# A change to a kernel

A Trainium2 kernel in raw Bass. Each change is traced through the code before it is run; then its result is given, and at the end why.

## The inputs

From the reference program:

~~~python
kernel_name = 'mk_macaron_d1_jaxref_r8_05fe4f'
~~~

The reference program's inputs, by name, type and shape:

~~~text
L0_attn_x: float32 [8, 512, 128]
L0_attn_Wq: float32 [128, 128]
L0_attn_Wk: float32 [128, 64]
L0_attn_Wv: float32 [128, 64]
L0_attn_Wo: float32 [128, 128]
L0_attn_head_scales: float32 [8]
L0_attn_head_dirs: float32 [8, 3]
L0_ffn_gate_w: float32 [16, 128]
L0_ffn_w1: float32 [16, 128, 512]
L0_ffn_w2: float32 [16, 512, 128]
~~~

## The kernel

This version passes the check below. Parts that the changes do not touch are left out, as marked.

~~~python
from contextlib import ExitStack
import numpy as np
import concourse.bass as bass
from concourse import mybir
F32 = mybir.dt.float32
BF16 = mybir.dt.bfloat16
I32 = mybir.dt.int32
ALU = mybir.AluOpType
ACT = mybir.ActivationFunctionType
X = mybir.AxisListType.X
P = 128
B, T, D = 8, 512, 128
TOKENS = B * T
TILES = TOKENS // P
TB = T // P
H, KV, HD = 8, 4, 16
G = H // KV
SINKS = 4
E, FF = 16, 512
CAP = 320
# ... lines 21 to 29 left out
MASKED = -1e30
PAYS = 4
RG = P // KV
HEADS = H + KV
SINK_FROM = 2
ST = TB - SINK_FROM
def constants():
# ... lines 37 to 39 left out
    def add(name, a):
        a = np.ascontiguousarray(a, np.float32).reshape(P, -1)
        tabs[name] = a
        cols[name] = a.shape[1]
# ... lines 44 to 55 left out
    own_kv = (row // RG == np.arange(KV)[None, :]) & (row % RG < SINKS)
# ... lines 57 to 66 left out
    own = np.where(p[None, :] <= q[:, None], 0.0, MASKED)
# ... lines 68 to 84 left out
class Count:
# ... lines 86 to 92 left out
    def value(self):
        at = self.base + self.local
        return at if self.turn is None else self.turn * self.per + at
# ... lines 96 to 98 left out
class Bank:
    def __init__(self):
        self.last = None
    def take(self, eng, i, sem, reads, wait=lambda eng, s, value: eng.wait_ge(s, value)):
        if self.last is not None:
            s, value, at = self.last
            v = value(at if isinstance(at, int) == isinstance(i, int) else i - 1)
            if not isinstance(v, int) or v > 0:
                wait(eng, s, v)
        self.last = (sem, reads, i)
    def drain(self, eng, i):
        s, value, at = self.last
        eng.wait_ge(s, value(at if isinstance(at, int) else i - 1))
def macaron(nc, x, Wq, Wk, Wv, Wo, head_scales, head_dirs, gate_w, w1, w2, out):
# ... lines 113 to 126 left out
    with ctx:
        def sb(name, shape, dt=F32):
            return ctx.enter_context(nc.sbuf_tensor(name, shape, dt))
        def sem(name):
            return ctx.enter_context(nc.semaphore(name))
        cft = sb("cft", [P, cf.shape[1]])
        cht = sb("cht", [P, ch.shape[1]], BF16)
        tab = {k: cft[:, a:b] for k, (a, b) in at.items()}
# ... lines 135 to 150 left out
        stats = sb("stats", [P, TB, 6])
        mv_b = sb("mv", [P, B, TB, 2])
        veps_b = sb("veps", [P, B, TB])
        rstd_b = sb("rstd", [P, B, TB])
        mv, veps, rstd = ([a[:, b] for b in range(B)] for a in (mv_b, veps_b, rstd_b))
        nbias = sb("nbias", [P, TB])
        xn = sb("xn", [P, TB, D])
# ... lines 158 to 160 left out
        lexp = sb("lexp", [P, TB, E])
        lsum = sb("lsum", [P, TB])
        cand = sb("cand", [P, TB, E])
        first = sb("first", [P, TB])
# ... lines 165 to 168 left out
        limit = sb("limit", [P, TB])
# ... lines 170 to 181 left out
        astats = sb("astats", [P, TB, 6])
        amv = sb("amv", [P, TB, 2])
        aveps = sb("aveps", [P, TB])
# ... lines 185 to 205 left out
        vsink = [sb(f"vsink{i}", [P, P]) for i in range(2)]
        probs = [sb(f"probs{i}", [P, KV, 2, G, P]) for i in range(2)]
        ou = sb("ou", [P, G, P])
        rden = sb("rden", [P, G, KV])
        on = sb("on", [P, D])
        oT = sb("oT", [P, P])
        sc = [ctx.enter_context(nc.psum_tensor(f"sc{i}", [P, 2, 512], F32)) for i in range(2)]
# ... lines 213 to 219 stand in the diff
        fresh_out = [sem("fresh_out0"), sem("fresh_out1")]
        x_in = [sem("x_in0"), sem("x_in1")]
        x_copied = sem("x_copied")
        x1_in = sem("x1_in")
        rows_in = sem("rows_in")
# ... lines 225 to 232 left out
        r_var = sem("r_var")
        r_rstd = sem("r_rstd")
        r_shift = sem("r_shift")
        r_xn = sem("r_xn")
        r_turned = sem("r_turned")
        r_xnT = sem("r_xnT")
        r_logits = sem("r_logits")
        r_diff = sem("r_diff")
# ... lines 241 to 246 left out
        scattered = [sem(f"scattered{i}") for i in range(PAYS)]
# ... lines 248 to 257 left out
        a_var = sem("a_var")
        a_rstd = sem("a_rstd")
        a_shift = sem("a_shift")
        a_xn = sem("a_xn")
# ... lines 262 to 268 left out
        a_vs = sem("a_vs")
        a_vsink = sem("a_vsink")
# ... lines 271 to 275 left out
        sink_ready = sem("sink_ready")
        nm_ready = sem("nm_ready")
# ... lines 278 to 283 left out
        st_exp = sem("st_exp")
# ... lines 285 to 291 left out
        x_added = sem("x_added")
        N_WEIGHTS = 8
        def wait(eng, s, value):
            if not isinstance(value, int) or value > 0:
                eng.wait_ge(s, value)
        def wait_apart(eng, s, value):
            if isinstance(value, int):
                return wait(eng, s, value)
            value = eng.to_reg(value)
            eng.wait_ge(tables_in, 48)
            eng.wait_ge(s, value)
        def has(i, n):
            return not isinstance(i, int) or 0 <= i < n
        def sweep(eng, step, start, lo, hi, stop, counts=()):
# ... lines 306 to 315 left out
        def sweep2(eng, step, start, lo, hi, stop, counts=()):
# ... lines 317 to 329 left out
        HALVES = (range(0, TB // 2), range(TB // 2, TB))
        LAST = 2 * B - 1
        def scattered_of(b):
            return scattered[b % PAYS], 16 * TB * ((B + b) // PAYS)
# ... lines 334 to 343 left out
        def sink_tile(b, t):
            return b * ST + t - SINK_FROM
        block = ctx.enter_context(nc.Block())
        @block.sync
        def _(sp):
# ... lines 349 to 408 left out
            for b in range(B):
                wait(sp, x1_in, 16 * b)
                sp.dma_start(xall[:, TB * b:TB * (b + 1), :], x1_b[b]).then_inc(x1_in, 16)
            for a in range(PAIRS):
                sp.dma_start(slots_p[1][a], fresh[:]).then_inc(fresh_out[1], 16)
            for b in range(B):
                sp.wait_ge(x_added, TB * (b + 1))
# ... lines 416 to 420 left out
        def _(pe):
            mm, turn = nc.tensor.matmul, nc.tensor.transpose
            bank4, bank5, bank6, bank7 = Bank(), Bank(), Bank(), Bank()
            def warm(n, into=sc[1][:, 1, :]):
                for _ in range(n):
                    mm(into, identb, cht[:, 0:512], start=True, stop=True)
# ... lines 427 to 441 stand in the diff
            def r_ranks(g, i, g_of, bank, ps, ts=range(TB)):
                n = len(ts)
                pe.wait_ge(r_onehot, g + 1)
                if bank is not None:
                    bank.take(pe, i, r_based, lambda i: g_of(i) + 1)
                mm(ps[:, 0:n * E], tab16["upto"], onehot[:, ts[0]:ts[0] + n].rearrange("p t e -> p (t e)"), start=True, stop=False, skip_group_check=True)
                for t in range(n):
                    last = mm(ps[:, E * (t + 1):E * (n + 1)].rearrange("p (t e) -> p t e", e=E), tab16["ones"],
                              onehot[:, ts[0] + t:ts[0] + t + 1, :].to_broadcast([P, n - t, E]), start=False, stop=(t == n - 1), skip_group_check=True)
                last.then_inc(r_rank, 1)
            def route_step(k):
# ... lines 453 to 459 stand in the diff
                route_step(k)
            def experts(phase):
                g0 = PAIRS * phase
                def turn_in(p):
                    g = p + g0
                    wait(pe, e_rows, (max(g - 2, g0) if isinstance(p, int) else g - 2) * PC)
                    for c in range(PC):
                        pe.wait_ge(e_xn, g * PC + (c + 1))
                        last = turn(b4[:, P * c:P * (c + 1)] if c < 4 else b5[:, 0:P], en[:, c, :], ident)
# ... lines 469 to 530 left out
            def a_turn(bb, b):
                bank6.take(pe, b, a_xnT, lambda b: b + 4)
                for t in range(TB):
                    pe.wait_ge(a_xn, bb * TB + (t + 1))
                    last = turn(b6[:, P * t:P * (t + 1)], an[:, t, :], ident)
                last.then_inc(a_turned, 1)
# ... lines 537 to 555 left out
            def masks(n, t, h, maxed):
# ... lines 557 to 559 left out
                for jj in range(2):
                    bank = sc[h][:, jj, :].rearrange("p (b g q) -> p b g q", b=2, g=G)
                    mm(bank[:, lo:], identb, table[:, lo:].unsqueeze(2).to_broadcast([P, 2 - lo, G, P]),
                       start=True, stop=False, skip_group_check=True)
            def score(t, j, g):
                lo = 0 if t else P
                rows_j = slice(RG * j, RG * (j + 1))
                bank = sc[j // 2][:, j % 2, :].rearrange("p (g k) -> p g k", g=G)
# ... lines 568 to 570 left out
            def turned_score(t, j, kb):
                rows_j = slice(RG * j, RG * (j + 1))
                bank = sc[j // 2][:, j % 2, :].rearrange("p (b g q) -> p b g q", b=2, g=G)
                return mm(bank[:, kb], qkT[rows_j, t - 1 + kb, G * P:], qnT[t % 2][rows_j], start=False, stop=(kb == 1), skip_group_check=True)
            def both_scores(c, tc, k, t, h):
# ... lines 576 to 579 left out
                if fresh_half:
# ... lines 581 to 583 left out
                    wait(pe, st_exp, c * 2 - 3 + h)
                for i in range(2):
                    for jj in range(2):
                        if fresh_half:
                            last_s = score(tc, 2 * h + jj, i)
                            if i and jj:
                                last_s.then_inc(s_ready, 1)
                    for jj in range(2):
                        if old_half and (i or t):
# ... lines 593 to 601 stand in the diff
                last.then_inc(sink_ready, 1)
            def turned_sinks(k, t, b):
# ... lines 604 to 613 stand in the diff
                wait(pe, u_copied, n)
                wait(pe, o_normed, n)
                pe.wait_ge(st_exp, n * 2 + 2)
                first = 0 if t else 1
                for kb in range(first, 2):
                    for j in range(KV):
                        last = mm(b5[2 * HD * j:2 * HD * (j + 1), 0:G * P], vaug[:, t - 1 + kb, j, :],
                                  probs[t % 2][:, j, kb].rearrange("p g q -> p (g q)"),
                                  start=(kb == first), stop=(t < SINK_FROM and kb == 1), skip_group_check=True)
                if t < SINK_FROM:
                    last.then_inc(pv_ready, 1)
            def sink_product(t, bb):
                pe.wait_ge(ps_exp, sink_tile(bb, t) + 1)
                pe.wait_ge(a_vsink, bb + 1)
                mm(b5[:, 0:G * P], vsink[bb % 2][:, :], psT[t % 2][:, :], start=False, stop=True, skip_group_check=True).then_inc(pv_ready, 1)
# ... lines 629 to 633 left out
            def turn_out(n, b, d, t=0):
                pe.wait_ge(o_normed, n + 1)
                if t >= SINK_FROM:
                    pe.wait_ge(o_copied, n)
                else:
                    bank4.take(pe, b, o_copied, lambda b: b * TB + d + 1)
                turn(b4[:, 3 * P:4 * P], on[:, :], ident).then_inc(o_turned, 1)
            def project(n, b, d):
                pe.wait_ge(o_copied, n + 1)
                bank7.take(pe, b, x_added, lambda b: b * TB + d + 1)
                mm(b7[:, 0:D], oT[:, :], wo[:, :], start=True, stop=True).then_inc(wo_ready, 1)
# ... lines 645 to 651 stand in the diff
                    if has(k, TILES):
                        turn_qn(k, t, b)
                    if has(f, TILES):
# ... lines 655 to 666 stand in the diff
                    if has(f, TILES):
# ... lines 668 to 712 stand in the diff
            pe.wait_ge(st_exp, 2 * TILES)
            pe.wait_ge(u_copied, TILES)
            bank4.drain(pe, 0)
            bank6.drain(pe, 0)
            bank7.drain(pe, 0)
            experts(1)
        @block.scalar
        def _(act):
            act.wait_ge(gw_turned, 1)
            nc.scalar.copy(gwT[:, :], b6[:, 0:E]).then_inc(gw_copied, 1)
            def normalise(n0, dst, r, nb, done, which=range(TB)):
                for t in which:
                    nc.scalar.activation(dst[:, t, :], tiles(n0 + t, 1).rearrange("p a d -> p (a d)"), ACT.Identity,
                                         scale=r[:, t:t + 1], bias=nb[:, t:t + 1]).then_inc(done, 1)
            def r_norm_wait(g):
                wait_apart(act, r_turned, min(g, LAST))
                wait_apart(act, r_shift, g + 1)
            def r_copy(g, ps=b4, ts=range(TB)):
                act.wait_ge(r_turned, g + 1)
                wait(act, r_logits, min(g, LAST))
                nc.scalar.copy(xnT[:, ts[0]:ts[-1] + 1].rearrange("p t c -> p (t c)"), ps[:, P * ts[0]:P * (ts[-1] + 1)]).then_inc(r_xnT, 1)
            def r_exps(g, ts=range(TB)):
                act.wait_ge(r_diff, g + 1)
                some = slice(ts[0], ts[-1] + 1)
                nc.scalar.activation(lexp[:, some].rearrange("p t e -> p (t e)"), ldiff[:, some].rearrange("p t e -> p (t e)"), ACT.Exp).then_inc(r_exp, 1)
            def r_pay(b, ts=range(TB)):
                act.wait_ge(*scattered_of(b))
                nc.scalar.copy(pay[b % PAYS][:, ts[0]:ts[-1] + 1, 0:D], tiles(b * TB + ts[0], len(ts))).then_inc(r_payx, 1)
            def route_step(k):
# ... lines 742 to 745 left out
                if has(k, B):
                    r_exps(k)
                    act.wait_ge(x_in[k % 2], 16 * (k // 2 + 1))
                    wait(act, scattered[k % PAYS], 16 * TB * (k // PAYS))
# ... lines 750 to 781 left out
            def qkv_copy(bb, half):
                act.wait_ge(a_qkv, bb * 2 + half + 1)
                wait(act, a_roped, bb * 2)
                ps = b6[:, :].rearrange("p (u h d) -> p u h d", u=2, d=HD)
                nc.scalar.copy(qkv[:, 2 * half:2 * half + 2], ps[:, :, 0:H + KV])
                nc.scalar.copy(vall[:, bass.ds(bb * TB + 2 * half, 2)].rearrange("p u k d -> p u (k d)"),
                               b6[:, :].rearrange("p (u c) -> p u c", u=2)[:, :, D + KV * HD:]).then_inc(a_qkv_copied, 1)
            def sums_copy(f):
                act.wait_ge(pv_ready, f + 1)
                wait(act, u_turned, f)
                nc.scalar.copy(ou[:].rearrange("p g q -> p (g q)"), b5[:, 0:G * P]).then_inc(u_copied, 1)
            def out_copy(f):
                act.wait_ge(o_turned, f + 1)
                wait(act, wo_ready, f)
                nc.scalar.copy(oT[:, :], b4[:, 3 * P:4 * P]).then_inc(o_copied, 1)
            def qk_copy(d, td):
                act.wait_ge(qk_turned, d + 1)
                nc.scalar.copy(qkT[:, td, :], b4[:, 0:3 * P]).then_inc(qk_copied, 1)
            def qn_copy(k, t):
                act.wait_ge(qn_turned, k + 1)
                nc.scalar.copy(qnT[t % 2][:].rearrange("p g q -> p (g q)"), b6[:, 0:G * P]).then_inc(qn_copied, 1)
            def exps(k, t, h):
                act.wait_ge(st_ready, k * 2 + h + 1)
                wait(act, pv_ready, k - 1)
                if t:
                    nc.scalar.activation(probs[t % 2][:, 2 * h:2 * h + 2].rearrange("p j b g q -> p j (b g q)"),
                                         sc[h][:], ACT.Exp).then_inc(st_exp, 1)
                else:
                    nc.scalar.activation(probs[0][:, 2 * h:2 * h + 2, 1].rearrange("p j g q -> p j (g q)"),
                                         sc[h][:, :, G * P:2 * G * P], ACT.Exp).then_inc(st_exp, 1)
            def sink_exps(k, t, b):
                act.wait_ge(ps_ready, sink_tile(b, t) + 1)
                wait(act, pv_ready, k - 1)
                nc.scalar.activation(psT[t % 2][:, :], b4[:, 0:G * P], ACT.Exp).then_inc(ps_exp, 1)
            def anT_copy(bb):
                act.wait_ge(a_turned, bb + 1)
                wait(act, a_qkv, bb * 2)
                nc.scalar.copy(anT[:].rearrange("p t c -> p (t c)"), b6[:, :]).then_inc(a_xnT, 1)
            def step(b):
                for t in range(TB):
                    k = b * TB + t
                    d, e, f = k + 2, k - 1, k - 2
                    td, te = (t + 2) % TB, (t - 1) % TB
# ... lines 825 to 831 stand in the diff
                        qn_copy(k, t)
                    if has(d, TILES):
                        qk_copy(d, td)
                    if t == 1 and has(b + 3, B) and b > -2:
                        a_norm_wait(b + 3)
                        normalise((b + 3) * TB, an, arstd, anbias, a_xn, (0, 1))
                    if t == 3 and has(b - 1, B):
                        r_norm_wait(b - 1 + B)
# ... lines 840 to 845 stand in the diff
                        sink_exps(k, t, b)
                    if t == 2 and has(b + 3, B):
                        anT_copy(b + 3)
                    if t < 2 and has(b + 2, B):
                        qkv_copy(b + 2, t)
                    if t == 1 and has(b + 3, B):
                        if b <= -2:
# ... lines 853 to 876 stand in the diff
                normalise((B - 1) * TB, xn, rstd[1], nbias, r_xn, HALVES[1])
                r_copy(LAST + 1, turned, HALVES[1])
                r_exps(LAST + 1, HALVES[1])
                r_pay(B - 1, HALVES[1])
# ... lines 881 to 885 left out
        def _(dve):
            v = nc.vector
            chain = Count(vec_chain)
            def link(ins, wait=wait):
                ins.then_inc(vec_chain, 1)
                wait(dve, vec_chain, chain.up())
            def mark(ins):
                ins.then_inc(vec_chain, 1)
                return chain.up()
            def need(value):
                wait(dve, vec_chain, value)
# ... lines 897 to 911 stand in the diff
            def r_shift_of(g, s, ts=range(TB)):
                dve.wait_ge(r_rstd, g + 1)
                wait(dve, r_xn, min(g, LAST) * TB)
                shift(mv[s], rstd[s], nbias, r_shift, ts)
            def r_route(g, s, n, before, ps, ts=range(TB)):
                n_ts, some = len(ts), slice(ts[0], ts[-1] + 1)
                logits = ps[:, ts[0] * E:(ts[-1] + 1) * E].rearrange("p (t e) -> p t e", e=E)
                dve.wait_ge(r_logits, g + 1)
                largest = mark(v.tensor_reduce(lmax[:, some], logits, X, ALU.max))
                need(largest)
                v.tensor_tensor(ldiff[:, some], logits, lmax[:, some].unsqueeze(2).to_broadcast([P, n_ts, E]), ALU.subtract).then_inc(r_diff, 1)
                dve.wait_ge(r_diff, g + 1)
                candidates = mark(v.scalar_tensor_tensor(cand[:, some], ldiff[:, some], 0.0, tab["descend"].unsqueeze(1).to_broadcast([P, n_ts, E]), ALU.is_equal, ALU.mult))
                need(candidates)
                chosen = mark(v.tensor_reduce(first[:, some], cand[:, some], X, ALU.max))
                need(chosen)
                v.tensor_tensor(onehot[:, some], cand[:, some], first[:, some].unsqueeze(2).to_broadcast([P, n_ts, E]), ALU.is_equal).then_inc(r_onehot, 1)
                wait(dve, scattered[s], before)
                v.tensor_copy(pay[s][:, some, MEAN], mv[n][:, some, 0])
# ... lines 931 to 949 stand in the diff
                link(v.tensor_tensor(valid[:, some], slot[:, some], limit[:, some], ALU.is_lt))
# ... lines 951 to 959 stand in the diff
            r_means(0)
            dve.wait_ge(tables_in, 48)
            fresh_ranks()
            r_shift_of(0, 0)
            r_means(1)
            r_means(2)
            r_shift_of(1, 1)
# ... lines 967 to 978 left out
            def experts(phase):
                g0 = PAIRS * phase
                def norm(p):
# ... lines 982 to 984 left out
                    for c in range(PC):
                        r = rows[:, bass.ds(p, 1), c, :].rearrange("p a w -> p (a w)")
                        v.tensor_scalar(en[:, c, :], r[:, 0:D], r[:, MEAN:MEAN + 1], r[:, RSTD:RSTD + 1], ALU.subtract, ALU.mult).then_inc(e_xn, 1)
                def copy_in(p):
# ... lines 989 to 992 left out
                    v.tensor_copy(enT[:, 4, :], b5[:, 0:P]).then_inc(e_xT, 1)
# ... lines 994 to 1015 left out
            def maxima(n, t, h):
# ... lines 1017 to 1021 left out
                for i in range(H // 2):
                    jj, g = i // G, i % G
                    head = KV * g + 2 * h + jj
                    ins = v.tensor_tensor_reduce(junk[:, head, lo:], sc[h][:, jj, 2 * P * g + lo:2 * P * (g + 1)], table[:, lo:],
# ... lines 1026 to 1037 left out
            def sink_keys(b):
                dve.wait_ge(qk_copied, b * TB + 1)
                wait(dve, sink_ready, b * ST)
# ... lines 1041 to 1043 left out
                v.tensor_tensor(ksink[:, :].rearrange("p (j s) -> p j s", s=SINKS), k0,
                                tab["sink_rows"].rearrange("p (j s) -> p j s", s=SINKS), ALU.mult).then_inc(a_ksink, 1)
            def bend(bb):
                dve.wait_ge(a_roped, bb * 2 + 2)
                q3 = qk[bb % 3][:, :, 0:H, 0:3]
                d4 = dirs[:].unsqueeze(1).to_broadcast([P, TB, H, 3])
                link(v.tensor_tensor(dprod[:], q3, d4, ALU.mult))
                link(v.tensor_reduce(dsum[:], dprod[:], X, ALU.add))
                link(v.tensor_tensor(dscaled[:], dsum[:], hs4[:].rearrange("p g j -> p (g j)").unsqueeze(1).to_broadcast([P, TB, H]), ALU.mult))
                link(v.tensor_tensor(dprod[:], dscaled[:].unsqueeze(3).to_broadcast([P, TB, H, 3]), d4, ALU.mult))
                v.tensor_tensor(q3, q3, dprod[:], ALU.add).then_inc(a_bent, 1)
            def add(n):
                dve.wait_ge(wo_ready, n + 1)
                xf = tiles(n, 1).rearrange("p a d -> p (a d)")
                v.tensor_tensor(xf, b7[:, 0:D], xf, ALU.add).then_inc(x_added, 1)
            def output(n):
                dve.wait_ge(u_turned, n + 1)
                o5 = b5[:, G * P:2 * G * P].rearrange("p (g j u d) -> p g j u d", g=G, u=2, d=HD)
                link(v.reciprocal(rden[:], o5[:, :, :, 1, 0]))
                wait(dve, o_turned, n)
                v.tensor_tensor(on[:, :].rearrange("p (j g d) -> p g j d", g=G, d=HD), o5[:, :, :, 0],
                                rden[:].unsqueeze(3).to_broadcast([P, G, KV, HD]), ALU.mult).then_inc(o_normed, 1)
            def r_means_half(h):
                dve.wait_ge(x_added, (B - 1) * TB + HALVES[h][-1] + 1)
                dve.wait_ge(r_xn, LAST * TB)
                means((B - 1) * TB, stats, mv[1], veps[1], r_var, HALVES[h])
            def a_means(bb):
                dve.wait_ge(x1_in, (bb + 1) * 16)
                wait(dve, a_xn, bb * TB)
                means(bb * TB, astats, amv, aveps, a_var)
# ... lines 1074 to 1084 stand in the diff
                        shift(amv, arstd, anbias, a_shift)
                    if has(c, TILES):
                        maxima(c, tc, 0)
                    if t == 3 and b == -2:
                        dve.wait_ge(a_qkv_copied, 2)
                        rotate(v, link, 1, 0)
# ... lines 1091 to 1134 stand in the diff
            for b in range(-3, B):
                step(b)
            closing()
            experts(1)
        @block.gpsimd
        def _(pool):
            gp = nc.gpsimd
            chain = Count(pool_chain)
            def link(ins):
                ins.then_inc(pool_chain, 1)
                pool.wait_ge(pool_chain, chain.up())
# ... lines 1146 to 1153 left out
            def rstds(g, ve, r, var, done):
                pool.wait_ge(var, g + 1)
                gp.tensor_tensor(r[:, :], ve[:, :], nhalf[:, 0], ALU.pow).then_inc(done, 1)
            def rstds_of_two(g):
                pool.wait_ge(r_var, g + 2)
                gp.tensor_tensor(rstd_b[:, g:g + 2], veps_b[:, g:g + 2], nhalf[:], ALU.pow).then_inc(r_rstd, 2)
            def scatter(g, s, phase, which=range(TB)):
                wait_apart(pool, r_slots, g + 1)
                wait_apart(pool, r_payx, g + 1)
                for t in which:
                    gp.indirect_dma_start(out=slots_d[phase], out_offset=bass.IndirectOffsetOnAxis(ap=slot_i[s][:, t:t + 1], axis=0),
                                          in_=pay[s][:, t, :], in_offset=None, bounds_check=E * CAP - 1, oob_is_err=False).then_inc(scattered[s], 16)
# ... lines 1166 to 1215 left out
            def rstds_of_half(h):
                ts = HALVES[h]
# ... lines 1218 to 1249 left out
~~~

## The check

Each version is built for the chip and then run in the instruction-level simulator with its race detector on. The run must end, and the outputs must be finite and agree with the reference within bounds. A version can fail by a data race, a semaphore race, a deadlock, NaN or inf, wrong values, a read of memory that it has not written, or a refusal by the build. The simulator fills memory that was never written with NaN and refuses most reads of bytes that still belong to an earlier tile.

## Change 1, to the kernel above

~~~diff
--- before.py
+++ after.py
@@ -213,7 +213,7 @@
         b4, b5, b6, b7 = (ctx.enter_context(nc.psum_tensor(f"b{i}", [P, 512], F32)) for i in (4, 5, 6, 7))
         hid = [sc[0][:, 0, 0:CAP], sc[0][:, 1, 0:CAP], sc[1][:, 0, 0:CAP], sc[1][:, 1, 0:CAP]]
         yps = [b6[:, 0:CAP], b7[:, 0:CAP]]
-        b7s = b7[:, 2 * D:2 * D + H * SINKS]
+        b7r, b7s, b7v = b7[:, D:2 * D], b7[:, 2 * D:2 * D + H * SINKS], b7[:, 3 * D:4 * D]
         tables_in = sem("tables_in")
         weights_in = sem("weights_in")
         fresh_made = sem("fresh_made")
@@ -427,15 +427,17 @@
             pe.wait_ge(tables_in, 48)
             bank6.take(pe, 0, gw_copied, lambda i: 1)
             turn(b6[:, 0:E], gw[:, :], ident[0:E, 0:E]).then_inc(gw_turned, 1)
+            def beside(eng, s, value):
+                pass
             def r_turn(g, i, g_of, bank, ps, normed, ts=range(TB)):
                 bank.take(pe, i, r_xnT, lambda i: g_of(i) + 1)
                 for t in ts:
                     pe.wait_ge(r_xn, normed + (t + 1))
                     last = turn(ps[:, P * t:P * (t + 1)], xn[:, t, :], ident)
                 last.then_inc(r_turned, 1)
-            def r_logit(g, i, g_of, bank, ps, ts=range(TB)):
+            def r_logit(g, i, g_of, bank, ps, ts=range(TB), free=lambda eng, s, value: eng.wait_ge(s, value)):
                 pe.wait_ge(r_xnT, g + 1)
-                bank.take(pe, i, r_diff, lambda i: g_of(i) + 1)
+                bank.take(pe, i, r_diff, lambda i: g_of(i) + 1, free)
                 for t in ts:
                     last = mm(ps[:, E * t:E * (t + 1)], xnT[:, t, :], gwT[:, :], start=(t == ts[0]), stop=(t == ts[-1]), skip_group_check=True)
                 last.then_inc(r_logits, 1)
@@ -453,7 +455,7 @@
                 if has(k + 1, B):
                     r_turn(k + 1, k, lambda i: i + 1, bank4, b4, (k + 1) * TB)
                 if has(k, B):
-                    r_ranks(k, k, lambda i: i, bank7, b7)
+                    r_ranks(k, k, lambda i: i, bank7, b7r)
                 if has(k + 1, B):
                     r_logit(k + 1, k, lambda i: i + 1, bank5, b5)
             for k in range(-1, B):
@@ -593,9 +595,9 @@
                             last_t = turned_score(t, 2 * (1 - h) + jj, i)
                             if i and jj:
                                 last_t.then_inc(st_ready, 1)
-            def sink_scores(t, b):
+            def sink_scores(t, b, free):
                 pe.wait_ge(a_ksink, b + 1)
-                bank7.take(pe, b, nm_ready, lambda b: b * TB + t + 1)
+                bank7.take(pe, b, nm_ready, lambda b: b * TB + t + 1, free)
                 for g in range(G):
                     last = mm(b7s[:, KV * SINKS * g:KV * SINKS * (g + 1)], qkT[:, t, P * g:P * (g + 1)], ksink[:, :],
                               start=(g == 0), stop=(g == G - 1), skip_group_check=True)
@@ -604,10 +606,10 @@
                 pe.wait_ge(qn_copied, k + 1)
                 bank4.take(pe, b, ps_exp, lambda b: sink_tile(b, t) + 1)
                 mm(b4[:, 0:G * P], ksinkb[:, :, :].rearrange("p j s -> p (j s)"), qnT[t % 2][:].rearrange("p g q -> p (g q)"), start=True, stop=True).then_inc(ps_ready, 1)
-            def sink_values(b):
-                bank7.take(pe, b, a_vsink, lambda b: b + 1)
+            def sink_values(b, free):
+                bank7.take(pe, b, a_vsink, lambda b: b + 1, free)
                 pe.wait_ge(v_copied, b * TB + 1)
-                mm(b7[:, 0:P], tab["repeat"][0:SINKS, :],
+                mm(b7v, tab["repeat"][0:SINKS, :],
                    vaug[0:SINKS, 0].rearrange("p j c -> p (j c)"), start=True, stop=True).then_inc(a_vs, 1)
             def values(n, t):
                 pe.wait_ge(v_copied, n + 1)
@@ -645,7 +647,7 @@
             def step(b):
                 for t in range(TB):
                     k = b * TB + t
-                    c, d, e, f = k + 1, k + 2, k - 1, k - 2
+                    c, d, e, f, o = k + 1, k + 2, k - 1, k - 2, k - 3
                     tc, td, te = (t + 1) % TB, (t + 2) % TB, (t - 1) % TB
                     be, bd = b + (t - 1) // TB, b + (t + 2) // TB
                     both_scores(c, tc, k - 1, te, 0)
@@ -655,12 +657,19 @@
                         turn_sums(f)
                     if has(d, TILES):
                         turn_qk(d, td, bd, b, t + 2)
+                    free = wait
+                    if has(o, TILES):
+                        project(o, b, t - 3)
+                        free = beside
                     if t == 0 and has(b, B):
-                        sink_values(b)
+                        sink_values(b, free)
+                        free = beside
+                    if t == 0 and has(b - 2, B):
+                        r_logit(b - 2 + B, b, lambda i: i - 2 + B, bank7, b7r, free=free)
+                    if t == 1 and has(b - 2, B):
+                        r_ranks(b - 2 + B, b, None, None, b7r)
                     if has(c, TILES) and tc >= SINK_FROM:
-                        sink_scores(tc, b)
-                    if t == 1 and has(b - 2, B):
-                        r_ranks(b - 2 + B, b, None, None, b7)
+                        sink_scores(tc, b, free)
                     both_scores(c, tc, k, t, 1)
                     if has(k, TILES) and t >= SINK_FROM:
                         turned_sinks(k, t, b)
@@ -668,45 +677,48 @@
                         turn_out(f, b, t - 2, t)
                     if has(e, TILES):
                         values(e, te)
-                    if t == 2 and has(b + 3, B):
-                        a_turn(b + 3, b)
-                        if b < -1:
-                            warm(2 if b == -3 else 5)
-                    if t == 0 and has(b - 2, B):
-                        r_logit(b - 2 + B, b, lambda i: i - 2 + B, bank7, b7)
                     if t < 2 and has(b + 2, B):
                         a_project(b + 2, b, t)
                         if t == 1 and b == -2:
                             warm(5)
                     if has(e, TILES) and te >= SINK_FROM:
                         sink_product(te, be)
-                    if has(f, TILES):
-                        project(f, b, t - 2)
+                    if t == 2 and has(b + 3, B):
+                        a_turn(b + 3, b)
+                        if b < -1:
+                            warm(2 if b == -3 else 5)
                     if t == 3 and has(b - 1, B):
-                        r_turn(b - 1 + B, b, lambda i: i - 1 + B, bank4, b4, (b - 1 + B) * TB)
+                        r_turn(b - 1 + B, b, lambda i: i - 1 + B, bank6, b6, (b - 1 + B) * TB)
             def closing():
                 full, late = LAST - 1, (LAST, LAST + 1)
+                turned, logits, ranks = sc[1][:, 0, :], sc[0][:, 0, :], sc[0][:, 1, :]
+                bank_t, bank_l, bank_r = Bank(), Bank(), Bank()
                 both_scores(TILES, 0, TILES - 1, TB - 1, 0)
-                r_logit(full, B, lambda i: full, bank7, b7)
+                project(TILES - 3, B, -3)
                 turn_sums(TILES - 2)
+                pe.wait_ge(st_exp, 2 * TILES - 1)
+                r_logit(full, B, lambda i: full, bank_l, logits)
+                turn_out(TILES - 2, B, -2)
                 values(TILES - 1, TB - 1)
                 sink_product(TB - 1, B - 1)
-                turned, logits, ranks = sc[1][:, 0, :], sc[0][:, 0, :], sc[0][:, 1, :]
-                bank_t, bank_l, bank_r = Bank(), Bank(), Bank()
-                r_ranks(full, B, lambda i: full, bank_r, ranks)
-                turn_out(TILES - 2, B, -2)
-                r_turn(late[0], B, lambda i: late[0], bank_t, turned, LAST * TB, HALVES[0])
                 project(TILES - 2, B, -2)
                 turn_sums(TILES - 1)
+                r_ranks(full, B, lambda i: full, bank_r, ranks)
+                warm(1)
+                turn_out(TILES - 1, B, -1)
+                warm(2)
+                r_turn(late[0], B, lambda i: late[0], bank_t, turned, LAST * TB, HALVES[0])
+                project(TILES - 1, B, -1)
+                warm(1)
                 r_logit(late[0], B, lambda i: late[0], bank_l, logits, HALVES[0])
-                turn_out(TILES - 1, B, -1)
-                project(TILES - 1, B, -1)
+                warm(8)
                 r_ranks(late[0], B, lambda i: late[0], bank_r, ranks, HALVES[0])
-                warm(6, b5[:, :])
                 r_turn(late[1], B, lambda i: late[1], bank_t, turned, LAST * TB, HALVES[1])
-                warm(2, b5[:, :])
+                warm(2)
                 r_logit(late[1], B, lambda i: late[1], bank_l, logits, HALVES[1])
+                warm(8)
                 r_ranks(late[1], B, lambda i: late[1], bank_r, ranks, HALVES[1])
+                warm(16)
             for b in range(-3, B):
                 step(b)
             closing()
@@ -825,7 +837,7 @@
                     if has(f, TILES):
                         sums_copy(f)
                     if t == 0 and has(b - 2, B):
-                        r_copy(b - 2 + B)
+                        r_copy(b - 2 + B, b6)
                     if has(e, TILES):
                         exps(e, te, 1)
                     if has(k, TILES):
@@ -840,6 +852,8 @@
                         normalise((b - 1) * TB, xn, rstd[0], nbias, r_xn, (0, 1))
                     if has(k, TILES):
                         exps(k, t, 0)
+                    if t == 3 and has(b - 1, B):
+                        normalise((b - 1) * TB, xn, rstd[0], nbias, r_xn, (2, 3))
                     if has(f, TILES):
                         out_copy(f)
                     if has(k, TILES) and t >= SINK_FROM:
@@ -853,24 +867,22 @@
                             a_norm_wait(b + 3)
                             normalise((b + 3) * TB, an, arstd, anbias, a_xn, (0, 1))
                         normalise((b + 3) * TB, an, arstd, anbias, a_xn, (2, 3))
-                    if t == 3 and has(b - 1, B):
-                        normalise((b - 1) * TB, xn, rstd[0], nbias, r_xn, (2, 3))
                     if t == 0 and has(b - 2, B):
                         r_exps(b - 2 + B)
                         r_pay(b - 2)
             def closing():
                 turned = sc[1][:, 0, :]
                 sums_copy(TILES - 2)
-                r_copy(LAST - 1)
+                r_copy(LAST - 1, b6)
                 exps(TILES - 1, TB - 1, 1)
+                out_copy(TILES - 2)
                 r_exps(LAST - 1)
+                sums_copy(TILES - 1)
                 r_pay(B - 2)
                 r_norm_wait(LAST)
                 normalise((B - 1) * TB, xn, rstd[1], nbias, r_xn, HALVES[0])
-                out_copy(TILES - 2)
+                out_copy(TILES - 1)
                 r_copy(LAST, turned, HALVES[0])
-                sums_copy(TILES - 1)
-                out_copy(TILES - 1)
                 r_exps(LAST, HALVES[0])
                 r_pay(B - 1, HALVES[0])
                 r_norm_wait(LAST + 1)
@@ -897,15 +909,20 @@
             def fresh_ranks():
                 v.tensor_copy(base[:, :], tab["base"])
                 link(v.tensor_copy(tok_now[:, :], tab["token"]))
-            def means(n0, st, m, ve, done, ts=range(TB)):
-                some = slice(ts[0], ts[-1] + 1)
+            def bn_stats(n0, st, ts):
                 for t in ts:
                     ins = v.bn_stats(st[:, t, :], tiles(n0 + t, 1).rearrange("p a d -> p (a d)"))
-                link(ins, wait_apart)
+                mark(ins)
+            def aggregate(st, m, ve, done, ts=range(TB)):
+                some = slice(ts[0], ts[-1] + 1)
+                need(chain.value())
                 for t in ts:
                     ins = v.bn_aggr(m[:, t, :], st[:, t, :])
                 link(ins)
                 v.tensor_scalar(ve[:, some], m[:, some, 1], EPS, None, ALU.add).then_inc(done, 1)
+            def means(n0, st, m, ve, done, ts=range(TB)):
+                bn_stats(n0, st, ts)
+                aggregate(st, m, ve, done, ts)
             def shift(m, r, nb, done, ts=range(TB)):
                 some = slice(ts[0], ts[-1] + 1)
                 v.scalar_tensor_tensor(nb[:, some], m[:, some, 0], -1.0, r[:, some], ALU.mult, ALU.mult).then_inc(done, 1)
@@ -931,19 +948,21 @@
                 v.tensor_copy(pay[s][:, some, RSTD], rstd[n][:, some])
                 v.tensor_copy(pay[s][:, some, TOKEN], tok_now[:, some])
                 v.tensor_scalar(tok_now[:, some], tok_now[:, some], float(T), None, ALU.add)
-            def r_places(g, ps=b7, ts=range(TB)):
+            def r_places(g, ps=b7r, ts=range(TB)):
                 n_ts, some = len(ts), slice(ts[0], ts[-1] + 1)
                 dve.wait_ge(r_rank, g + 1)
                 link(v.tensor_tensor(place[:, some], ps[:, 0:n_ts * E].rearrange("p (t e) -> p t e", e=E),
                                      base[:, :].unsqueeze(1).to_broadcast([P, n_ts, E]), ALU.add))
                 v.tensor_tensor(base[:, :], ps[:, n_ts * E:(n_ts + 1) * E], base[:, :], ALU.add).then_inc(r_based, 1)
-            def r_slot(g, s, ts=range(TB)):
+            def r_own(g, ts=range(TB)):
                 some = slice(ts[0], ts[-1] + 1)
                 v.tensor_tensor(place[:, some], place[:, some], onehot[:, some], ALU.mult)
                 dve.wait_ge(r_exp, g + 1)
-                summed = mark(v.tensor_reduce(lsum[:, some], lexp[:, some], X, ALU.add))
-                v.tensor_scalar(limit[:, some], first[:, some], -float(CAP), float((E + 1) * CAP), ALU.mult, ALU.add)
-                need(summed)
+                v.tensor_reduce(lsum[:, some], lexp[:, some], X, ALU.add)
+                return mark(v.tensor_scalar(limit[:, some], first[:, some], -float(CAP), float((E + 1) * CAP), ALU.mult, ALU.add))
+            def r_slot(g, s, own, ts=range(TB)):
+                some = slice(ts[0], ts[-1] + 1)
+                need(own)
                 slotted = mark(v.tensor_reduce(slot[:, some], place[:, some], X, ALU.add))
                 doubled = mark(v.tensor_scalar(lsum[:, some], lsum[:, some], 2.0, None, ALU.mult))
                 need(slotted)
@@ -951,9 +970,9 @@
                 v.reciprocal(pay[s][:, some, WEIGHT], lsum[:, some])
                 link(v.scalar_tensor_tensor(slot[:, some], slot[:, some], NOWHERE, valid[:, some], ALU.subtract, ALU.mult))
                 v.tensor_scalar(slot_i[s][:, some], slot[:, some], NOWHERE, None, ALU.add).then_inc(r_slots, 1)
-            def r_place(g, s, ps=b7, ts=range(TB)):
+            def r_place(g, s, ps=b7r, ts=range(TB)):
                 r_places(g, ps, ts)
-                r_slot(g, s, ts)
+                r_slot(g, s, r_own(g, ts), ts)
             def r_means(k):
                 dve.wait_ge(x_in[k % 2], 16 * (k // 2 + 1))
                 means(k * TB, stats, mv[k], veps[k], r_var)
@@ -1074,11 +1093,11 @@
             def sink_rows_of(b):
                 dve.wait_ge(a_vs, b + 1)
                 wait(dve, pv_ready, (b - 1) * TB)
-                v.tensor_tensor(vsink[b % 2][:, :], b7[:, 0:P], tab["own_kv"], ALU.mult).then_inc(a_vsink, 1)
+                v.tensor_tensor(vsink[b % 2][:, :], b7v, tab["own_kv"], ALU.mult).then_inc(a_vsink, 1)
             def step(b):
                 for t in range(TB):
                     k = b * TB + t
-                    c, f = k + 1, k - 2
+                    c, f, o = k + 1, k - 2, k - 3
                     tc = (t + 1) % TB
                     if t == 0 and has(b + 3, B):
                         dve.wait_ge(a_rstd, b + 4)
@@ -1091,44 +1110,58 @@
                     if has(f, TILES):
                         output(f)
                     if t == 0 and has(b, B):
+                        dve.wait_ge(a_vs, b + 1)
+                    if t == 0 and has(b - 2, B):
+                        dve.wait_ge(r_logits, b - 2 + B + 1)
+                    if has(c, TILES) and tc >= SINK_FROM:
+                        dve.wait_ge(sink_ready, sink_tile(b, tc) + 1)
+                    if has(o, TILES):
+                        add(o)
+                    if t == 0 and has(b, B):
                         sink_rows_of(b)
                         sink_keys(b)
                     if t == 1 and has(b - 2, B):
                         r_places(b - 2 + B)
+                        owned = r_own(b - 2 + B)
                     if t == 3 and has(b - 1, B):
                         r_shift_of(b - 1 + B, 0)
-                    if t == 3 and has(b + 2, B):
-                        bend(b + 2)
                     if t == 2 and has(b - 1, B):
-                        dve.wait_ge(x_added, b * TB)
                         dve.wait_ge(r_xn, (b - 1 + B) * TB)
-                        means((b - 1) * TB, stats, mv[0], veps[0], r_var)
+                        bn_stats((b - 1) * TB, stats, (0, 1, 2))
+                    if t == 3 and has(b + 4, B):
+                        dve.wait_ge(x1_in, (b + 5) * 16)
+                        bn_stats((b + 4) * TB, astats, range(TB))
                     if has(c, TILES):
                         maxima(c, tc, 1)
                         least(c, tc, b + (t + 1) // TB)
                     if t == 1 and has(b - 2, B):
-                        r_slot(b - 2 + B, (b - 2) % PAYS)
+                        r_slot(b - 2 + B, (b - 2) % PAYS, owned)
+                    if t == 2 and has(b - 1, B):
+                        dve.wait_ge(x_added, b * TB)
+                        bn_stats((b - 1) * TB, stats, (3,))
+                        aggregate(stats, mv[0], veps[0], r_var)
                     if t == 3 and has(b + 4, B):
-                        a_means(b + 4)
+                        wait(dve, a_xn, (b + 4) * TB)
+                        aggregate(astats, amv, aveps, a_var)
+                    if t == 3 and has(b + 2, B):
+                        bend(b + 2)
                     if t == 0 and has(b - 2, B):
-                        r_route(b - 2 + B, (b - 2) % PAYS, 0, scattered_of(b - 2)[1], b7)
-                    if has(f, TILES):
-                        add(f)
-                if b == B - 1:
-                    r_means_half(0)
+                        r_route(b - 2 + B, (b - 2) % PAYS, 0, scattered_of(b - 2)[1], b7r)
             def closing():
                 logits, ranks = sc[0][:, 0, :], sc[0][:, 1, :]
-                r_route(LAST - 1, (B - 2) % PAYS, 0, scattered_of(B - 2)[1], b7)
+                add(TILES - 3)
+                output(TILES - 2)
+                r_means_half(0)
+                r_route(LAST - 1, (B - 2) % PAYS, 0, scattered_of(B - 2)[1], logits)
                 r_shift_of(LAST, 1, HALVES[0])
-                output(TILES - 2)
-                r_place(LAST - 1, (B - 2) % PAYS, ranks)
                 add(TILES - 2)
                 output(TILES - 1)
-                r_route(LAST, (B - 1) % PAYS, 1, scattered_of(B - 1)[1], logits, ts=HALVES[0])
+                r_place(LAST - 1, (B - 2) % PAYS, ranks)
                 add(TILES - 1)
                 r_means_half(1)
+                r_route(LAST, (B - 1) % PAYS, 1, scattered_of(B - 1)[1], logits, ts=HALVES[0])
+                r_shift_of(LAST + 1, 1, HALVES[1])
                 r_place(LAST, (B - 1) % PAYS, ranks, HALVES[0])
-                r_shift_of(LAST + 1, 1, HALVES[1])
                 r_route(LAST + 1, (B - 1) % PAYS, 1, scattered_of(B - 1)[1], logits, ts=HALVES[1])
                 r_place(LAST + 1, (B - 1) % PAYS, ranks, HALVES[1])
             a_means(0)
~~~

### Trace

**1. Hunks in order.**
- PSUM names: `b7r` = b7 columns 128–255, `b7s` = 256–287, `b7v` = 384–511; `project` keeps 0–127.
- PE helpers: `beside` is a no-op wait. `r_logit`, `sink_scores` and `sink_values` take `free`. Route-phase ranks go to `b7r`.
- PE step: `project(o)`, with `o = k - 3`, moves up. `sink_values`, `r_logit`, `r_ranks` and `sink_scores` follow it. `a_turn` moves down. `r_turn` goes from bank4/b4 to bank6/b6.
- PE closing: the last full-tile logits go to `sc[0][:,0]`, with a wait on `st_exp`; the order and warms change.
- ACT: `r_copy` reads b6, `normalise (2,3)` moves up, closing is reordered.
- DVE: `means` splits into `bn_stats` and `aggregate`, `r_slot` into `r_own` and `r_slot`. `add(o)` sits behind three early waits, `bend` moves, closing is reordered.

**2. Sizes.** Logits need 4·16 = 64 columns and ranks (4+1)·16 = 80. Both fit in `b7r`'s 128, and the other three ranges are disjoint. All lie in one bank. By the Trainium skill's PSUM page, a starting matmul clears bits over the whole bank but leaves data. Does one group's start break another's accumulation? `r_ranks` is the long accumulating group; it is issued without a break on PE, whose matmuls run in program order. No group is left open across another's start.

**3. b7, `beside` without a wait: can PE write while DVE reads the bank?** Trip b=2, t=0: k=8, o=5. `project(5)` waits for the previous take, `project(4)` at t=3, so for `x_added` ≥ 5. Then `sink_values(2)` and `r_logit(8)` write with no wait. DVE, before `add(5)`, executes `dve.wait_ge(a_vs, 3)` and `dve.wait_ge(r_logits, 9)`, so it reads nothing in b7 until all three writes are complete. It then reads in `add`, `sink_rows_of`, and last `r_route`, which raises `r_diff` to 9.

At t=1, `project(6)` waits for `r_diff` ≥ 9, behind all those reads. `r_ranks` and `sink_scores(2)` follow. DVE waits for `sink_ready`, which is later on PE than the ranks, before `add(6)` and `r_places`. At t=2, `project(7)` waits for `nm_ready` ≥ 2·4+2+1 = 11, from the tile-10 pass placed after `r_places`. At t=3 the take waits for `nm_ready` ≥ 12. The exact line raising `nm_ready` is left out; its meaning is unchanged.

First trips: b=0, t=0 has o = -3, so `free=wait` and `sink_values(0)` waits normally. At t=1, `sink_scores` waits for `a_vsink` ≥ 1; at t=2 for `nm_ready` ≥ 3. At t=3 o=0 and `project(0)` waits for 4. The bank is handed over as a whole each time.

**4. Cycles around the early DVE waits.** `r_logit(8)` needs `r_xnT` ≥ 9, from ACT's `r_copy(8, b6)` near the start of t=0, ahead of `exps(e, te, 1)`. Before it, `sums_copy(f)` needs `pv_ready` from the prior PE step. `project(o)` needs `o_copied` from the prior step's `out_copy`, whose `wo_ready` ≥ f is met by `project(o)` of that step, issued before `turn_out(f)`. At t=1, `r_ranks` needs `r_onehot` from the end of DVE's t=0, which needs only t=0 scores. No printed edge points forward.

**5. b6 and b4.** `r_turn(b-1+8)` at t=3 takes bank6 after `turn_qn`, so waits for `qn_copied`. At the next t=0 `turn_qn` waits for `r_xnT`; for b=2 the value is (1-1+8)+1 = 9, and `r_copy(8, b6)` makes the ninth. On ACT `r_copy` precedes `qn_copy`, so this does not lock. The removed bank4 take leaves `turned_sinks` at t=3 as last owner; `turn_qk` then waits for its `ps_exp`. `turn_out` at t≥2 takes nothing, but ACT runs `out_copy` before `sink_exps`, so that `ps_exp` covers both reads.

**6. `bn_stats` without the old `x_added` wait.** At t=2, tiles 0–2 of b-1 are read. Tile 2 was added at t=1. Is the read held, given that the VectorE page denies same-engine visibility without a wait? `output(f)` at t=2 has `link(v.reciprocal(...))`, a wait on a DVE instruction later than that add. It precedes the `bn_stats`. For tile 3, `dve.wait_ge(x_added, b * TB)` stands before `bn_stats(..., (3,))`, and `add(o)` with o = 4b-1 has issued earlier in that step. `need(chain.value())` then covers all four statistics. `a_xn` is still waited for before `aggregate` overwrites `amv`, and `r_xn` before `mv[0]`.

**7. `r_own`.** Its mark is on `limit`, last of three instructions in DVE's FIFO; `need(own)` precedes reads of `place` and `lsum`. `r_exp` is awaited before `lexp`. `owned` is assigned at t=1 under the same condition as its use.

**8. Closing.** `project(29)` needs `o_copied` 30, from the last step. `st_exp` ≥ 63 is `exps(31, 3, 0)`, so `sc[0]` is read out before `r_logit(14)` writes it; the preceding old-half scores write `sc[1]`. `values(31)` waits for `st_exp` ≥ 64 before any warm touches `sc[1][:,1]`. DVE's `add(29)`, `output(30)` and `r_means_half(0)` need `wo_ready` 30, `u_turned` 31 and `x_added` 30, all supplied. `r_route(14)` reads the new logits bank. `r_ranks(14)` goes to the other bank of `sc[0]`.

For the late halves, `r_turn(15)` needs `r_xn`, through `r_shift_of(15)`, issued before `add(30)`. `project(31)` precedes `r_logit(15)`, and `add(31)` precedes `r_route(15)`: consistent. `lexp` is safe, since `r_place(14)` precedes `r_route(15)`. Drains resolve to `o_copied` 32, `r_xnT` 15, `x_added` 32.

**9. Pool order.** `r_shift_of(16)` now precedes `r_place(15)`. Should Pool scatter 15 before the second half's rstd, these would lock. Those Pool lines are left out. The old DVE order already made `r_means_half(1)` before `r_place(15)`, which suits rstd first. Likewise `aggregate` at t=2 now follows `least`; any Pool dependence there is unseen.

**10. Weighing.** The riskiest new access is the unguarded PE writes into b7 through `beside`. They are closed by `project`'s real take together with DVE's waits on `a_vs`, `r_logits` and `sink_ready` ahead of `add(o)`. No printed line gives a fault. The residual risk is a deadlock through the unseen Pool order. The forecast is a pass.

Verdict before the run: it passes the check (chance of passing: 77 in 100).

### Result

The version passed the check. It also gave the right result on a Trainium2 chip.

## Why change 1 passed

A near version deadlocked:

~~~text
DeadlockException: Deadlock detected!
simulate(): machine quiescent with 12 timeline(s) still parked — deadlock:
  Core 0: DVE waits for an instruction of its own.
  The program has branches, so an instruction said to be still to come may never run.
  Core 0: DVE is stuck at I-6524 (EventSemaphore, just before kernel.py:908): x_added (Sem185) is 29 and must be >= 30. DVE I-6556 (TensorTensor, kernel.py:1071) would add 1, but comes 20 instructions after this wait, on the same engine; 2 more instructions would add to it.
[cut]
~~~

From that version to this one (the hunks that bear on the fault; 8 others are left out):

~~~diff
--- before.py
+++ after.py
@@ -692,26 +692,32 @@
             def closing():
                 full, late = LAST - 1, (LAST, LAST + 1)
+                turned, logits, ranks = sc[1][:, 0, :], sc[0][:, 0, :], sc[0][:, 1, :]
+                bank_t, bank_l, bank_r = Bank(), Bank(), Bank()
                 both_scores(TILES, 0, TILES - 1, TB - 1, 0)
-                r_logit(full, B, lambda i: full, bank7, b7)
+                project(TILES - 3, B, -3)
                 turn_sums(TILES - 2)
-                project(TILES - 3, B, -3)
+                pe.wait_ge(st_exp, 2 * TILES - 1)
+                r_logit(full, B, lambda i: full, bank_l, logits)
+                turn_out(TILES - 2, B, -2)
                 values(TILES - 1, TB - 1)
                 sink_product(TB - 1, B - 1)
-                turned, logits, ranks = sc[1][:, 0, :], sc[0][:, 0, :], sc[0][:, 1, :]
-                bank_t, bank_l, bank_r = Bank(), Bank(), Bank()
-                r_ranks(full, B, lambda i: full, bank_r, ranks)
-                turn_out(TILES - 2, B, -2)
-                r_turn(late[0], B, lambda i: late[0], bank_t, turned, LAST * TB, HALVES[0])
                 project(TILES - 2, B, -2)
                 turn_sums(TILES - 1)
+                r_ranks(full, B, lambda i: full, bank_r, ranks)
+                warm(1)
+                turn_out(TILES - 1, B, -1)
+                warm(2)
+                r_turn(late[0], B, lambda i: late[0], bank_t, turned, LAST * TB, HALVES[0])
+                project(TILES - 1, B, -1)
+                warm(1)
                 r_logit(late[0], B, lambda i: late[0], bank_l, logits, HALVES[0])
-                turn_out(TILES - 1, B, -1)
-                project(TILES - 1, B, -1)
+                warm(8)
                 r_ranks(late[0], B, lambda i: late[0], bank_r, ranks, HALVES[0])
-                warm(6, b5[:, :])
                 r_turn(late[1], B, lambda i: late[1], bank_t, turned, LAST * TB, HALVES[1])
-                warm(2, b5[:, :])
+                warm(2)
                 r_logit(late[1], B, lambda i: late[1], bank_l, logits, HALVES[1])
+                warm(8)
                 r_ranks(late[1], B, lambda i: late[1], bank_r, ranks, HALVES[1])
+                warm(16)
             for b in range(-3, B):
                 step(b)
@@ -1141,21 +1147,20 @@
                         bend(b + 2)
                     if t == 0 and has(b - 2, B):
-                        r_route(b - 2 + B, (b - 2) % PAYS, 0, scattered_of(b - 2)[1], b7)
-                if b == B - 1:
-                    r_means_half(0)
+                        r_route(b - 2 + B, (b - 2) % PAYS, 0, scattered_of(b - 2)[1], b7r)
             def closing():
                 logits, ranks = sc[0][:, 0, :], sc[0][:, 1, :]
-                r_route(LAST - 1, (B - 2) % PAYS, 0, scattered_of(B - 2)[1], b7)
+                add(TILES - 3)
+                output(TILES - 2)
+                r_means_half(0)
+                r_route(LAST - 1, (B - 2) % PAYS, 0, scattered_of(B - 2)[1], logits)
                 r_shift_of(LAST, 1, HALVES[0])
-                output(TILES - 2)
-                add(TILES - 3)
-                r_place(LAST - 1, (B - 2) % PAYS, ranks)
                 add(TILES - 2)
                 output(TILES - 1)
-                r_route(LAST, (B - 1) % PAYS, 1, scattered_of(B - 1)[1], logits, ts=HALVES[0])
+                r_place(LAST - 1, (B - 2) % PAYS, ranks)
                 add(TILES - 1)
                 r_means_half(1)
+                r_route(LAST, (B - 1) % PAYS, 1, scattered_of(B - 1)[1], logits, ts=HALVES[0])
+                r_shift_of(LAST + 1, 1, HALVES[1])
                 r_place(LAST, (B - 1) % PAYS, ranks, HALVES[0])
-                r_shift_of(LAST + 1, 1, HALVES[1])
                 r_route(LAST + 1, (B - 1) % PAYS, 1, scattered_of(B - 1)[1], logits, ts=HALVES[1])
                 r_place(LAST + 1, (B - 1) % PAYS, ranks, HALVES[1])
~~~

The near version broke at the statistics of the last batch's first half. `r_means_half(0)` waits for `x_added` ≥ (8 − 1)·4 + 1 + 1 = 30, and DVE alone raises `x_added`, in `add`.

The change delays `add` from `f = k - 2` to `o = k - 3`. In the last step k = 31, so the loop ends with `add(28)` and `x_added` is 29. In the kernel before the change the loop ended with `add(29)`, so its `r_means_half(0)` under `if b == B - 1:` found 30.

The near version kept that call at the end of the last step, while `add(TILES - 3)` stood later, in `closing()`. Its message says exactly this: DVE stuck with `x_added` at 29, needing 30, and the next increment (I-6556) on the same engine 20 instructions later. An engine's queue cannot pass its own wait, so nothing could release it; the rule follows from the code and the message.

This version deletes the call from `step` and begins `closing()` with `add(TILES - 3)`, `output(TILES - 2)`, `r_means_half(0)`. `add(29)` needs `wo_ready` 30, from PE's `project(TILES - 3)`, which waits for `o_copied` 30, raised by the last step's `out_copy(29)`. The count reaches 30 before the wait.

The trace in hindsight. The forecast was right. Step 8 decided it: it lists `r_means_half(0)` with `x_added` 30 behind `add(29)`. It did not say that the call had moved out of the last step, or that the loop ends at 29, and step 10 ranked the `beside` writes as riskiest instead.

Step 4 is false in "which needs only t=0 scores": `r_route` also waits for `r_logits`, and DVE waits for `a_vs` before it. The conclusion stands.

Steps 3 (raising of `nm_ready`), 5 (`turn_qn`, `turn_qk`) and 9 (Pool order) rested partly on left-out lines. The pass settles step 9's deadlock doubt for this program.

To carry over. When a producer is delayed by one iteration in a software pipeline, recount its semaphore at the end of the loop against every wait on the same engine there, and check that the leftover increments stand ahead of those waits in the epilogue.
